# A change to a kernel

A Trainium2 kernel in Tile for eight cores. Each change is traced through the code before it is run; then its result is given, and at the end why.

## The reference

~~~python
import numpy as np
import jax
import jax.numpy as jnp
def _softmax(x, axis=-1):
    return jax.nn.softmax(x, axis=axis)
def _gelu(x):
    return jax.nn.gelu(x, approximate=True)
def _silu(x):
    return jax.nn.silu(x)
def _sigmoid(x):
    return jax.nn.sigmoid(x)
def _layernorm(x, axis=-1, eps=1e-05):
    m = jnp.mean(x, axis=axis, keepdims=True)
    v = jnp.var(x, axis=axis, keepdims=True)
    return (x - m) / jnp.sqrt(v + eps)
def _scatter_add(tgt, idx, src, axis=0):
    return tgt.at[idx].add(src)
def _segment_sum(src, seg, n):
    return jax.ops.segment_sum(src, seg, n)
kernel_name = 'mk_seq_postln_d1_jaxref_r8_9c6664'
def setup_float32(seed: int=0):
    np.random.seed(seed)
    _w = jnp.asarray
    def _L0_attn_setup():
        import jax, jax.numpy as jnp
        import numpy as np
        DIM = 128
        key = jax.random.key(0)
        kx, kw = jax.random.split(key)
        x = jax.random.normal(kx, (4, 256, DIM), dtype=jnp.float32)
        W_qkv = jax.random.normal(kw, (3 * DIM, DIM), dtype=jnp.float32) * DIM ** (-0.5)
        return {'x': x, 'W_qkv': W_qkv}
    _L0_attn_in = _L0_attn_setup()
    def _L0_ffn_setup():
        import jax, jax.numpy as jnp
        import numpy as np
        E, K, D, H = (8, 2, 128, 256)
        B, S = (1, 128)
        def _grouped_swiglu(x_sorted, counts, w1, w2, w3):
            if hasattr(jax.lax, 'ragged_dot'):
                gs = counts.astype(jnp.int32)
                h = jax.nn.silu(jax.lax.ragged_dot(x_sorted, w1, gs)) * jax.lax.ragged_dot(x_sorted, w3, gs)
                return jax.lax.ragged_dot(h, w2, gs)
            pos = jnp.arange(x_sorted.shape[0])
            eid = jnp.searchsorted(jnp.cumsum(counts), pos, side='right')
            out = jnp.zeros((x_sorted.shape[0], w2.shape[-1]), x_sorted.dtype)
            for e in range(w1.shape[0]):
                xm = jnp.where((eid == e)[:, None], x_sorted, 0.0)
                he = jax.nn.silu(xm @ w1[e]) * (xm @ w3[e])
                out = out + he @ w2[e]
            return out
        key = jax.random.key(0)
        k0, k1, k2, k3, k4 = jax.random.split(key, 5)
        sD = 1.0 / np.sqrt(D)
        sH = 1.0 / np.sqrt(H)
        return {'hidden_states': jax.random.normal(k0, (B, S, D), jnp.float32), 'gate_w': jax.random.normal(k1, (E, D), jnp.float32) * sD, 'w1': jax.random.normal(k2, (E, D, H), jnp.float32) * sD, 'w2': jax.random.normal(k3, (E, H, D), jnp.float32) * sH, 'w3': jax.random.normal(k4, (E, D, H), jnp.float32) * sD}
    _L0_ffn_in = _L0_ffn_setup()
    _d = {'L0_attn_x': _L0_attn_in['x'], 'L0_attn_W_qkv': _L0_attn_in['W_qkv'], 'L0_ffn_gate_w': _L0_ffn_in['gate_w'], 'L0_ffn_w1': _L0_ffn_in['w1'], 'L0_ffn_w2': _L0_ffn_in['w2'], 'L0_ffn_w3': _L0_ffn_in['w3']}
    _x0 = _d['L0_attn_x']
    _d['L0_attn_x'] = jax.random.normal(jax.random.fold_in(jax.random.key(0), 1), (32, 256, 128), dtype=_x0.dtype)
    del _x0
    return _d
def reference_float32(L0_attn_x, L0_attn_W_qkv, L0_ffn_gate_w, L0_ffn_w1, L0_ffn_w2, L0_ffn_w3):
    def _L0_attn_ref(x, W_qkv):
        import jax, jax.numpy as jnp
        import numpy as np
        DIM = 128
        qkv = jnp.einsum('bnd,ed->bne', x, W_qkv)
        B, N, _ = qkv.shape
        qkv = qkv.reshape(B, N, 3, DIM).transpose(2, 0, 1, 3)
        q, k, v = (qkv[0], qkv[1], qkv[2])
        scale = DIM ** (-0.5)
        attn = jnp.einsum('bnd,bmd->bnm', q * scale, k)
        attn = jax.nn.softmax(attn, axis=-1)
        out = jnp.einsum('bnm,bmd->bnd', attn, v)
        return out
    def _L0_ffn_ref(hidden_states, gate_w, w1, w2, w3):
        import jax, jax.numpy as jnp
        import numpy as np
        E, K, D, H = (8, 2, 128, 256)
        B, S = (1, 128)
        def _grouped_swiglu(x_sorted, counts, w1, w2, w3):
            if hasattr(jax.lax, 'ragged_dot'):
                gs = counts.astype(jnp.int32)
                h = jax.nn.silu(jax.lax.ragged_dot(x_sorted, w1, gs)) * jax.lax.ragged_dot(x_sorted, w3, gs)
                return jax.lax.ragged_dot(h, w2, gs)
            pos = jnp.arange(x_sorted.shape[0])
            eid = jnp.searchsorted(jnp.cumsum(counts), pos, side='right')
            out = jnp.zeros((x_sorted.shape[0], w2.shape[-1]), x_sorted.dtype)
            for e in range(w1.shape[0]):
                xm = jnp.where((eid == e)[:, None], x_sorted, 0.0)
                he = jax.nn.silu(xm @ w1[e]) * (xm @ w3[e])
                out = out + he @ w2[e]
            return out
        x = hidden_states.reshape(-1, D)
        N = x.shape[0]
        scores = jax.nn.softmax(x @ gate_w.T, axis=-1)
        top_scores, sel = jax.lax.top_k(scores, K)
        sel_flat = sel.T.reshape(-1)
        scores_flat = top_scores.T.reshape(-1)
        order = jnp.argsort(sel_flat, stable=True)
        tok_sorted = order % N
        scores_sorted = scores_flat[order]
        counts = jnp.bincount(sel_flat, length=E)
        x_sorted = x[tok_sorted]
        y = _grouped_swiglu(x_sorted, counts, w1, w2, w3)
        weighted = y * scores_sorted[:, None]
        out = jnp.zeros((N, D), x.dtype).at[tok_sorted].add(weighted)
        return out.reshape(hidden_states.shape)
    x = L0_attn_x
    x = _layernorm(x + _L0_attn_ref(x, L0_attn_W_qkv), axis=-1)
    x = _layernorm(x + _L0_ffn_ref(x, L0_ffn_gate_w, L0_ffn_w1, L0_ffn_w2, L0_ffn_w3), axis=-1)
    return x
_drawn_inputs = setup_float32
def setup_float32(seed=0):
    import zlib
    import numpy as np
    out = dict(_drawn_inputs(seed))
    spreads = {}
    factors = {}
    for name, (base, spread) in spreads.items():
        noise = np.random.default_rng([zlib.crc32(name.encode()), seed]).standard_normal(out[name].shape)
        drawn = base * np.exp(spread * noise) if base else spread * noise
        out[name] = jnp.asarray(drawn.astype(out[name].dtype))
    for name, factor in factors.items():
        out[name] = (out[name] * factor).astype(out[name].dtype)
    return out
def setup_inputs():
    return {k: jnp.asarray(v).astype(jnp.bfloat16) for k, v in setup_float32(0).items()}
def reference(**inputs):
    out = reference_float32(**{k: v.astype(jnp.float32) for k, v in inputs.items()})
    return jax.tree.map(lambda v: v.astype(jnp.bfloat16), out)
~~~

## The kernel

This version passes the check below. Lines that stand in the diff are not repeated here, as marked.

~~~python
from concourse import mybir
from concourse.libnrt import (
    TRN2_NUM_CORES_PER_NODE,
    PhysicalAddress,
    get_dma_mask_from_physical,
    logical_to_physical_core_id,
)
from concourse.kernels.custom_comms.operand import DstId, remote_transfer
BF = mybir.dt.bfloat16
F32 = mybir.dt.float32
ALU = mybir.AluOpType
ACTF = mybir.ActivationFunctionType
AX = mybir.AxisListType
NCORE = 8
P = 128
D = 128
H = 256
E = 8
B = 4
# ... lines 20 to 25 stand in the diff
    base = arm.logical - arm.logical % NCORE
    node4 = arm.node_id_4
    dst = logical_to_physical_core_id(base % TRN2_NUM_CORES_PER_NODE, node4, trn_type="TRN2")
    pa = PhysicalAddress.from_phys(dst)
    mask = get_dma_mask_from_physical(arm.pa.phys, dst)
    return DstId(rid=pa.rid, pnc=pa.pnc), mask
def kernel(tc, ins, outs):
    nc = tc.nc
# ... lines 34 to 55 stand in the diff
        nc.sync.dma_start(out=x_sb[:, 2:4], in_=xr[:, 2:4])
        nc.scalar.dma_start(out=gw_sb[:], in_=gw[:, :])
# ... lines 58 to 309 stand in the diff
                    to, mask = _route_to_rank0(arm)
                    for b in range(B):
                        cc.remote_dma_fused([
                            remote_transfer(
                                dst_ids=[to], dma_engine_mask=mask, remote_sem=cc.sems[b].sem,
                                src=y_sb[:, b].rearrange("p j d -> p (j d)"),
                                dst=recv[:, r - 1, b].rearrange("p j d -> p (j d)"),
                            )
                        ])
                else:
                    cc.wait_entry_barrier(synchronizes=[])
                    total = 0
                    for k in range(1, NCORE):
                        src = logical_to_physical_core_id(
                            (arm.logical + k) % TRN2_NUM_CORES_PER_NODE, arm.node_id_4, trn_type="TRN2"
                        )
                        total += bin(get_dma_mask_from_physical(src, arm.pa.phys)).count("1")
                    for b in range(B):
                        cc.wait_inc(cc.sems[b], total, acquire=[recv[:, :, b]])
                        nc.sync.dma_start(
                            out=outr[:, 0, b], in_=y_sb[:, b].rearrange("p j d -> p (j d)")
                        )
                        nc.sync.dma_start(
                            out=outr[:, 1:, b], in_=recv[:, :, b].rearrange("p r j d -> p r (j d)")
                        )
~~~

## The check

Each version is built for the chip and then run in the instruction-level simulator with its race detector on. The run must end, and the outputs must be finite and agree with the reference within bounds. A version can fail by a data race, a semaphore race, a deadlock, NaN or inf, wrong values, a read of memory that it has not written, or a refusal by the build. The simulator fills memory that was never written with NaN and refuses most reads of bytes that still belong to an earlier tile. Tile gives a tile its slot at its first write; tiles of one tag take their slots in the order in which the code first writes them, while other ready work may be reordered; a deadlock over slots is found when the kernel is built.

## Change 1, to the kernel above

~~~diff
--- before.py
+++ after.py
@@ -20,6 +20,73 @@
 J = 2
 T = P * J
 EPS = 1e-5
+class Plan:
+    LAT = {"PE": 200, "ACT": 170, "DVE": 130, "POOL": 110, "SP": 0}
+    def __init__(self, arrivals):
+        self.ops = []
+        self.writer = {}
+        self.readers = {}
+        self.arrivals = arrivals
+    def add(self, eng, dur, fn, r=(), w=(), prio=0, lat=None):
+        i = len(self.ops)
+        deps = set()
+        ready = 0
+        for k in r:
+            if k in self.writer:
+                deps.add(self.writer[k])
+            ready = max(ready, self.arrivals.get(k, 0))
+        for k in w:
+            if k in self.writer:
+                deps.add(self.writer[k])
+            deps.update(self.readers.get(k, ()))
+        deps.discard(i)
+        for k in r:
+            self.readers.setdefault(k, set()).add(i)
+        for k in w:
+            self.writer[k] = i
+            self.readers[k] = set()
+        self.ops.append((eng, dur, fn, sorted(deps), prio, self.LAT[eng] if lat is None else lat, ready))
+    def order(self):
+        n = len(self.ops)
+        start, done = [None] * n, [None] * n
+        free = {}
+        pend = [len(o[3]) for o in self.ops]
+        users = [[] for _ in range(n)]
+        for i, o in enumerate(self.ops):
+            for d in o[3]:
+                users[d].append(i)
+        avail = {}
+        at = [o[6] for o in self.ops]
+        for i in range(n):
+            if pend[i] == 0:
+                avail.setdefault(self.ops[i][0], set()).add(i)
+        seq = []
+        while len(seq) < n:
+            best = None
+            for eng, cand in avail.items():
+                f = free.get(eng, 0)
+                for i in cand:
+                    key = (max(f, at[i]), self.ops[i][4], i)
+                    if best is None or key < best:
+                        best = key
+            i = best[2]
+            eng, dur, _, _, _, lat, _ = self.ops[i]
+            start[i] = best[0]
+            free[eng] = best[0] + dur
+            done[i] = best[0] + dur
+            avail[eng].remove(i)
+            seq.append(i)
+            for u in users[i]:
+                pend[u] -= 1
+                same_pe = eng == "PE" and self.ops[u][0] == "PE"
+                at[u] = max(at[u], done[i] + (0 if same_pe else lat))
+                if pend[u] == 0:
+                    avail.setdefault(self.ops[u][0], set()).add(u)
+        return seq, start
+    def emit(self):
+        seq, _ = self.order()
+        for i in seq:
+            self.ops[i][2]()
 def input_shard_spec():
     return {"L0_attn_x": (("core_a", "core_b", "hbm"), None, None)}
 def _route_to_rank0(arm):
@@ -34,22 +101,60 @@
     x, wqkv, gw = ins["L0_attn_x"], ins["L0_attn_W_qkv"], ins["L0_ffn_gate_w"]
     w1, w2, w3 = ins["L0_ffn_w1"], ins["L0_ffn_w2"], ins["L0_ffn_w3"]
     out = outs[0]
+    V, S, G, PE = nc.vector, nc.scalar, nc.gpsimd, nc.tensor
     with (
         tc.sbuf_pool(name="const", bufs=1) as cp,
-        tc.sbuf_pool(name="att_sb", bufs=2) as ap,
-        tc.sbuf_pool(name="ffn_sb", bufs=4) as fp,
-        tc.psum_pool(name="ps_att", bufs=2) as pa_,
-        tc.psum_pool(name="ps_ffn", bufs=2) as pf,
+        tc.psum_pool(name="ps", bufs=1) as pp,
     ):
-        x_sb = cp.tile([P, B, J, D], BF, name="x_sb")
-        wq_sb = cp.tile([P, 3, D], BF, name="wq_sb")
-        gw_sb = cp.tile([E, D], BF, name="gw_sb")
-        w1_sb = cp.tile([P, E, H], BF, name="w1_sb")
-        w3_sb = cp.tile([P, E, H], BF, name="w3_sb")
-        w2_sb = cp.tile([P, E, 2, D], BF, name="w2_sb")
-        ident = cp.tile([P, P], BF, name="ident")
-        y_sb = cp.tile([P, B, J, D], BF, name="y_sb")
-        recv = cp.tile([P, NCORE - 1, B, J, D], BF, name="recv")
+        def sb(name, shape, dt=BF):
+            return cp.tile(shape, dt, name=name)
+        x_sb = sb("x_sb", [P, B, J, D])
+        wq_sb = sb("wq_sb", [P, 3, D])
+        gw_sb = sb("gw_sb", [E, D])
+        w1_sb = sb("w1_sb", [P, E, H])
+        w3_sb = sb("w3_sb", [P, E, H])
+        w2_sb = sb("w2_sb", [P, E, 2, D])
+        ident = sb("ident", [P, P])
+        y_sb = sb("y_sb", [P, B, J, D])
+        recv = sb("recv", [P, NCORE - 1, B, J, D])
+        mhalf = sb("mhalf", [P, J], F32)
+        A_sb = sb("A_sb", [P, D])
+        wvT = sb("wvT", [P, D])
+        gwT = sb("gwT", [P, E])
+        junk = sb("junk", [P, 1])
+        def each(name, shape, dt=BF):
+            return [sb(f"{name}{b}", shape, dt) for b in range(B)]
+        xT = each("xT", [P, J, P])
+        qT = each("qT", [P, J, P])
+        prob = each("prob", [P, J, T])
+        nmx = each("nmx", [P, J], F32)
+        ssum = each("ssum", [P, J], F32)
+        s2e = each("s2e", [P, J], F32)
+        vv = each("vv", [P, J, D])
+        xs = each("xs", [P, J, D])
+        x1 = each("x1", [P, J, D])
+        x1T = each("x1T", [P, J, P])
+        pT = each("pT", [P, J, J, P])
+        m8 = each("m8", [P, J, 8], F32)
+        sh = each("sh", [P, J, E], F32)
+        mask = each("mask", [P, J, E], F32)
+        th = each("th", [P, J, E], F32)
+        den = each("den", [P, J, E], F32)
+        rden = each("rden", [P, J, E], F32)
+        ex = each("ex", [P, J, E], F32)
+        exm = each("exm", [P, J, E], F32)
+        gs = each("gs", [P, J], F32)
+        rgs = each("rgs", [P, J], F32)
+        g = each("g", [P, J, E])
+        gT = each("gT", [4, 2, T])
+        gbc = each("gbc", [P, E, T])
+        xge = each("xge", [P, E, T])
+        NH = 6
+        hb = [sb(f"h{i}", [P, 2, T]) for i in range(NH)]
+        sl = [[sb(f"s{b}_{e}", [P, 2, T]) for e in range(E)] for b in range(B)]
+        bank = [pp.tile([P, 512], F32, name=f"bank{b}") for b in range(B)]
+        h1s = [pp.tile([P, 512], F32, name=f"h1s{i}") for i in range(2)]
+        h3s = [pp.tile([P, 512], F32, name=f"h3s{i}") for i in range(2)]
         xr = x.rearrange("b (p j) d -> p b j d", j=J)
         nc.sync.dma_start(out=x_sb[:, 0:2], in_=xr[:, 0:2])
         nc.scalar.dma_start(out=wq_sb[:], in_=wqkv.rearrange("(t e) d -> e t d", t=3))
@@ -58,252 +163,309 @@
         nc.sync.dma_start(out=w1_sb[:], in_=w1.rearrange("e d h -> d e h"))
         nc.sync.dma_start(out=w3_sb[:], in_=w3.rearrange("e d h -> d e h"))
         nc.sync.dma_start(out=w2_sb[:], in_=w2.rearrange("e (p c) d -> p e c d", c=2))
-        nc.gpsimd.memset(ident[:], 0.0)
-        nc.gpsimd.affine_select(
+        G.memset(ident[:], 0.0)
+        G.affine_select(
             out=ident[:], in_=ident[:], compare_op=ALU.not_equal, fill=1.0,
             base=0, pattern=[[-1, P]], channel_multiplier=1,
         )
-        mhalf = cp.tile([P, J], F32, name="mhalf")
-        nc.gpsimd.memset(mhalf[:], -0.5)
-        A_sb = cp.tile([P, D], BF, name="A_sb")
-        wvT = cp.tile([P, D], BF, name="wvT")
-        gwT = cp.tile([P, E], BF, name="gwT")
-        xT = cp.tile([P, B, J, P], BF, name="xT")
-        qT = cp.tile([P, B, J, P], BF, name="qT")
-        prob = cp.tile([P, B, J, T], BF, name="prob")
-        nmx = cp.tile([P, B, J], F32, name="nmx")
-        ssum = cp.tile([P, B, J], F32, name="ssum")
-        s2e = cp.tile([P, B, J], F32, name="s2e")
-        xs = cp.tile([P, B, J, D], BF, name="xs")
-        x1 = cp.tile([P, B, J, D], BF, name="x1")
-        x1T = cp.tile([P, B, J, P], BF, name="x1T")
-        def xpose(b):
-            t_ps = pa_.tile([P, J, P], BF, name="t_ps", tag="att")
+        G.memset(mhalf[:], -0.5)
+        pl = Plan({
+            "x0": 2400, "x1": 2400, "x2": 2600, "x3": 2600, "wq": 2400, "gw": 3200,
+            "w1": 5200, "w3": 6800, "w2": 8400,
+        })
+        add = pl.add
+        def lo_bf(b, n):
+            return bank[b][:, 0:n // 2].bitcast(BF)
+        def hi_bf(b, n):
+            return bank[b][:, 256:256 + n // 2].bitcast(BF)
+        def lo_f(b):
+            return bank[b][:, 0:256].rearrange("p (j d) -> p j d", j=J)
+        def hi_f(b):
+            return bank[b][:, 256:512].rearrange("p (j d) -> p j d", j=J)
+        def prep():
+            def f():
+                PE.matmul(h3s[0][:, 0:D], lhsT=wq_sb[:, 0], rhs=wq_sb[:, 1], start=True, stop=True)
+            add("PE", 107, f, r=["wq"], w=["h3_0"], prio=-10)
+            def f():
+                V.tensor_scalar(
+                    out=A_sb[:], in0=h3s[0][:, 0:D], scalar1=float(D) ** -0.5, scalar2=None, op0=ALU.mult
+                )
+            add("DVE", 190, f, r=["h3_0"], w=["A"], prio=-10)
+        def prep2():
+            wv_ps = h3s[1][:, 0:64].bitcast(BF)
+            gw_ps = h3s[1][:, 64:64 + E // 2].bitcast(BF)
+            def f():
+                PE.transpose(wv_ps, wq_sb[:, 2], ident[:])
+                PE.transpose(gw_ps, gw_sb[:], ident[:E, :E])
+            add("PE", 220, f, r=["wq", "gw"], w=["h3_1"], prio=30)
+            def f():
+                V.tensor_copy(out=wvT[:], in_=wv_ps)
+            add("DVE", 190, f, r=["h3_1"], w=["wvT"], prio=30)
+            def f():
+                V.tensor_copy(out=gwT[:], in_=gw_ps)
+            add("DVE", 65, f, r=["h3_1"], w=["gwT"], prio=130)
+        def attn_a(b, p0):
+            lo, hi, xb = f"lo{b}", f"hi{b}", f"x{b}"
+            t_ps = lo_bf(b, J * P).rearrange("p (j c) -> p j c", j=J)
+            def f():
+                for j in range(J):
+                    PE.transpose(t_ps[:, j], x_sb[:, b, j], ident[:])
+            add("PE", 214, f, r=[xb], w=[lo], prio=p0)
+            def f():
+                V.tensor_copy(out=xT[b][:], in_=t_ps)
+            add("DVE", 200, f, r=[lo], w=[f"xT{b}"], prio=p0)
+            def f():
+                PE.matmul(hi_f(b), lhsT=A_sb[:], rhs=xT[b][:], start=True, stop=True)
+            add("PE", 214, f, r=["A", f"xT{b}"], w=[hi], prio=p0)
+            def f():
+                S.copy(out=qT[b][:], in_=hi_f(b))
+            add("ACT", 264, f, r=[hi], w=[f"qT{b}"], prio=p0)
+            slot = (h1s + h3s)[b]
+            sk = ["h1_0", "h1_1", "h3_0", "h3_1"][b]
+            s_ps = slot[:].rearrange("p (j t) -> p j t", j=J)
+            def f():
+                for j in range(J):
+                    PE.matmul(s_ps[:, j], lhsT=qT[b][:, j], rhs=xT[b][:], start=True, stop=True)
+            add("PE", 428, f, r=[f"qT{b}", f"xT{b}"], w=[sk], prio=p0)
+            def f():
+                V.tensor_reduce(out=nmx[b][:], in_=s_ps, axis=AX.X, op=ALU.max, negate=True)
+            add("DVE", 598, f, r=[sk], w=[f"nmx{b}"], prio=p0)
             for j in range(J):
-                nc.tensor.transpose(t_ps[:, j], x_sb[:, b, j], ident[:])
-            nc.vector.tensor_copy(out=xT[:, b], in_=t_ps[:])
-        def prep_a():
-            a_ps = pa_.tile([P, D], F32, name="a_ps", tag="att")
-            nc.tensor.matmul(a_ps[:], lhsT=wq_sb[:, 0], rhs=wq_sb[:, 1], start=True, stop=True)
-            nc.vector.tensor_scalar(
-                out=A_sb[:], in0=a_ps[:], scalar1=float(D) ** -0.5, scalar2=None, op0=ALU.mult
-            )
-        def prep_w():
-            wv_ps = pa_.tile([P, D], BF, name="wv_ps", tag="att")
-            nc.tensor.transpose(wv_ps[:], wq_sb[:, 2], ident[:])
-            nc.vector.tensor_copy(out=wvT[:], in_=wv_ps[:])
-            gw_ps = pa_.tile([P, E], BF, name="gw_ps", tag="att")
-            nc.tensor.transpose(gw_ps[:], gw_sb[:], ident[:E, :E])
-            nc.vector.tensor_copy(out=gwT[:], in_=gw_ps[:])
-        def scores(b):
-            q_ps = pa_.tile([P, J, P], F32, name="q_ps", tag="att")
-            nc.tensor.matmul(q_ps[:], lhsT=A_sb[:], rhs=xT[:, b], start=True, stop=True)
-            nc.scalar.copy(out=qT[:, b], in_=q_ps[:])
-            s_ps = pf.tile([P, J, T], F32, name="s_ps", tag="h1" if b % 2 == 0 else "h3")
+                def f(j=j):
+                    S.activation(
+                        out=prob[b][:, j], in_=s_ps[:, j], func=ACTF.Exp,
+                        bias=nmx[b][:, j:j + 1], scale=1.0, accum_out=ssum[b][:, j:j + 1],
+                    )
+                add("ACT", 451, f, r=[sk, f"nmx{b}"], w=[f"prob{b}{j}", f"ssum{b}{j}"], prio=p0)
+        def attn_v(b, p0, on_act):
+            lo = f"lo{b}"
+            def f():
+                for j in range(J):
+                    PE.matmul(lo_f(b)[:, j], lhsT=xT[b][:, j], rhs=wvT[:], start=True, stop=True)
+            add("PE", 214, f, r=[f"xT{b}", "wvT"], w=[lo], prio=p0)
+            if on_act:
+                add("ACT", 264, lambda: S.copy(out=vv[b][:], in_=lo_f(b)), r=[lo], w=[f"v{b}"], prio=p0)
+            else:
+                add("DVE", 331, lambda: V.tensor_copy(out=vv[b][:], in_=lo_f(b)), r=[lo], w=[f"v{b}"], prio=p0)
+        def attn_b(b, p0):
+            lo, hi = f"lo{b}", f"hi{b}"
             for j in range(J):
-                nc.tensor.matmul(s_ps[:, j], lhsT=qT[:, b, j], rhs=xT[:, b], start=True, stop=True)
-            nc.vector.tensor_reduce(
-                out=nmx[:, b], in_=s_ps[:], axis=AX.X, op=ALU.max, negate=True
-            )
+                def f(j=j, eng=V if b == 0 else G):
+                    eng.tensor_scalar(
+                        out=xs[b][:, j], in0=x_sb[:, b, j], scalar1=ssum[b][:, j:j + 1], scalar2=None,
+                        op0=ALU.mult,
+                    )
+                add("DVE" if b == 0 else "POOL", 163 if b == 0 else 574, f,
+                    r=[f"ssum{b}{j}"], w=[f"xs{b}{j}"], prio=p0)
+            def f():
+                V.scalar_tensor_tensor(
+                    out=s2e[b][:], in0=ssum[b][:], scalar=EPS, in1=ssum[b][:], op0=ALU.mult, op1=ALU.mult
+                )
+            add("DVE", 71, f, r=[f"ssum{b}0", f"ssum{b}1"], w=[f"s2e{b}"], prio=p0)
+            pt_ps = hi_bf(b, 4 * P).rearrange("p (n m c) -> p n m c", m=J, n=J)
+            for nj in range(J):
+                def f(nj=nj):
+                    for mj in range(J):
+                        PE.transpose(pt_ps[:, nj, mj], prob[b][:, nj, mj * P:(mj + 1) * P], ident[:])
+                add("PE", 214, f, r=[f"prob{b}{nj}"], w=[hi if nj == 0 else f"hix{b}"], prio=p0)
+            if b == 0:
+                add("ACT", 264, lambda: S.copy(out=pT[b][:, 0], in_=pt_ps[:, 0]), r=[hi], w=[f"pT{b}0"], prio=p0)
+                add("DVE", 331, lambda: V.tensor_copy(out=pT[b][:, 1], in_=pt_ps[:, 1]),
+                    r=[f"hix{b}", hi], w=[f"pT{b}1"], prio=p0)
+            else:
+                add("ACT", 478, lambda: S.copy(out=pT[b][:], in_=pt_ps), r=[hi, f"hix{b}"],
+                    w=[f"pT{b}0", f"pT{b}1"], prio=p0)
+            def f():
+                PE.matmul(
+                    lo_f(b), lhsT=ident[:], rhs=xs[b][:], start=True, stop=False, skip_group_check=True
+                )
+                for nj in range(J):
+                    for mj in range(J):
+                        PE.matmul(
+                            lo_f(b)[:, nj], lhsT=pT[b][:, nj, mj], rhs=vv[b][:, mj],
+                            start=False, stop=(mj == J - 1), skip_group_check=True,
+                        )
+            add("PE", 640, f, r=[f"xs{b}0", f"xs{b}1", f"pT{b}0", f"pT{b}1", f"v{b}"], w=[lo], prio=p0)
+            ln(b, p0, "a", lo, lo_f(b), x1[b], s2e[b], [f"x10{b}", f"x11{b}"], b == 0)
+            t1_ps = hi_bf(b, J * P).rearrange("p (j c) -> p j c", j=J)
             for j in range(J):
-                nc.scalar.activation(
-                    out=prob[:, b, j], in_=s_ps[:, j], func=ACTF.Exp,
-                    bias=nmx[:, b, j:j + 1], scale=1.0, accum_out=ssum[:, b, j:j + 1],
-                )
+                def f(j=j):
+                    PE.transpose(t1_ps[:, j], x1[b][:, j], ident[:])
+                add("PE", 107, f, r=[f"x1{j}{b}"], w=[hi if j == 0 else f"hix{b}"], prio=p0)
+            add("ACT", 264, lambda: S.copy(out=x1T[b][:], in_=t1_ps), r=[hi, f"hix{b}"], w=[f"x1T{b}"], prio=p0)
+            l_ps = bank[b][:, 384:384 + J * E].rearrange("p (j e) -> p j e", j=J)
+            def f():
+                for j in range(J):
+                    PE.matmul(l_ps[:, j], lhsT=x1T[b][:, j], rhs=gwT[:], start=True, stop=True)
+            add("PE", 30, f, r=[f"x1T{b}", "gwT"], w=[hi, f"hix{b}"], prio=p0)
+            def f():
+                for j in range(J):
+                    V.max(out=m8[b][:, j], in_=l_ps[:, j])
+            add("DVE", 146, f, r=[hi], w=[f"m8{b}"], prio=p0)
+            def f():
+                V.tensor_tensor(
+                    out=sh[b][:], in0=l_ps, in1=m8[b][:, :, 0:1].to_broadcast([P, J, E]), op=ALU.subtract
+                )
+            add("DVE", 85, f, r=[hi, f"m8{b}"], w=[f"sh{b}"], prio=p0)
+            def f():
+                V.tensor_tensor(
+                    out=mask[b][:], in0=l_ps, in1=m8[b][:, :, 1:2].to_broadcast([P, J, E]), op=ALU.is_ge
+                )
+            add("DVE", 85, f, r=[hi, f"m8{b}"], w=[f"mask{b}"], prio=p0)
+            add("ACT", 107, lambda: S.activation(out=th[b][:], in_=sh[b][:], func=ACTF.Tanh, scale=0.5),
+                r=[f"sh{b}"], w=[f"th{b}"], prio=p0)
+            def f():
+                V.tensor_scalar(
+                    out=den[b][:], in0=th[b][:], scalar1=-1.0, scalar2=1.0, op0=ALU.mult, op1=ALU.add
+                )
+            add("DVE", 77, f, r=[f"th{b}"], w=[f"den{b}"], prio=p0)
+            add("DVE", 169, lambda: V.reciprocal(out=rden[b][:], in_=den[b][:]), r=[f"den{b}"], w=[f"rd{b}"], prio=p0)
+            def f():
+                V.scalar_tensor_tensor(
+                    out=ex[b][:], in0=th[b][:], scalar=1.0, in1=rden[b][:], op0=ALU.add, op1=ALU.mult
+                )
+            add("DVE", 85, f, r=[f"rd{b}", f"th{b}"], w=[f"ex{b}"], prio=p0)
+            add("DVE", 85, lambda: V.tensor_reduce(out=gs[b][:], in_=ex[b][:], axis=AX.X, op=ALU.add),
+                r=[f"ex{b}"], w=[f"gs{b}"], prio=p0)
+            add("DVE", 85, lambda: V.tensor_tensor(out=exm[b][:], in0=ex[b][:], in1=mask[b][:], op=ALU.mult),
+                r=[f"ex{b}", f"mask{b}"], w=[f"exm{b}"], prio=p0)
+            add("DVE", 81, lambda: V.reciprocal(out=rgs[b][:], in_=gs[b][:]), r=[f"gs{b}"], w=[f"rgs{b}"], prio=p0)
+            def f():
+                V.tensor_tensor(
+                    out=g[b][:], in0=exm[b][:], in1=rgs[b][:].unsqueeze(2).to_broadcast([P, J, E]), op=ALU.mult
+                )
+            add("DVE", 85, f, r=[f"exm{b}", f"rgs{b}"], w=[f"g{b}"], prio=p0)
+            nfast = 2 if b == 0 else 0
+            for q in range(nfast):
+                slot = h3s[q][:].rearrange("p (k j c) -> p k j c", k=2, j=J)
+                def f(q=q, slot=slot):
+                    for k in range(2):
+                        for j in range(J):
+                            PE.matmul(
+                                slot[:, k, j],
+                                lhsT=g[b][:, j, 2 * q + k:2 * q + k + 1].to_broadcast([P, P]),
+                                rhs=ident[:], start=True, stop=True,
+                            )
+                add("PE", 428, f, r=[f"g{b}"], w=[f"h3_{q}"], prio=p0)
+                def f(q=q, slot=slot):
+                    V.tensor_tensor(
+                        out=xge[b][:, 2 * q:2 * q + 2].rearrange("p k (j c) -> p k j c", j=J), in0=slot,
+                        in1=x1T[b][:].unsqueeze(1).to_broadcast([P, 2, J, P]), op=ALU.mult,
+                    )
+                add("DVE", 602, f, r=[f"h3_{q}", f"x1T{b}"], w=[f"xg{b}{2 * q}", f"xg{b}{2 * q + 1}"], prio=p0)
+            g_ps = lo_bf(b, 4 * P)[0:4].rearrange("e (k j c) -> e k j c", k=2, j=J)
+            def f():
+                for k in range(2):
+                    for j in range(J):
+                        PE.transpose(g_ps[:, k, j], g[b][:, j, k::2], ident[:])
+            add("PE", 428, f, r=[f"g{b}"], w=[lo, f"gps{b}"], prio=p0)
+            add("DVE", 331, lambda: V.tensor_copy(out=gT[b][:], in_=g_ps.rearrange("e k j p -> e k (j p)")),
+                r=[lo], w=[f"gT{b}"], prio=p0)
+            for q in range(nfast, 4):
+                def f(q=q):
+                    nc.sync.dma_start(
+                        out=gbc[b][:, 2 * q:2 * q + 2].rearrange("p k t -> p (k t)"),
+                        in_=gT[b][q:q + 1].rearrange("o k t -> o (k t)").unsqueeze(1).to_broadcast([1, P, 2 * T]),
+                    )
+                add("SP", 560, f, r=[f"gT{b}"], w=[f"gbc{b}{q}"], prio=p0, lat=2000)
+                def f(q=q):
+                    G.tensor_tensor(
+                        out=xge[b][:, 2 * q:2 * q + 2], in0=gbc[b][:, 2 * q:2 * q + 2],
+                        in1=x1T[b][:].rearrange("d j p -> d (j p)").unsqueeze(1).to_broadcast([P, 2, T]),
+                        op=ALU.mult,
+                    )
+                add("POOL", 1107, f, r=[f"gbc{b}{q}", f"x1T{b}"], w=[f"xg{b}{2 * q}", f"xg{b}{2 * q + 1}"],
+                    prio=1000 + b * 80 + q)
+        def ln(b, p0, nm, src_key, src, dst, eps_ap, dst_keys, split):
+            st = sb(f"st{nm}{b}", [P, 6], F32)
+            v = sb(f"lv{nm}{b}", [P, J], F32)
+            rs = sb(f"rs{nm}{b}", [P, J], F32)
+            nb = sb(f"nb{nm}{b}", [P, J], F32)
+            k = f"{nm}{b}"
+            add("DVE", 331, lambda: V.bn_stats(out=st[:], in_=src.rearrange("p j d -> p d j")),
+                r=[src_key], w=["st" + k], prio=p0)
+            if eps_ap is None:
+                add("DVE", 71, lambda: V.tensor_scalar(
+                    out=v[:], in0=st[:, 2::3], scalar1=1.0 / D, scalar2=EPS, op0=ALU.mult, op1=ALU.add
+                ), r=["st" + k], w=["v" + k], prio=p0)
+            else:
+                add("DVE", 71, lambda: V.scalar_tensor_tensor(
+                    out=v[:], in0=st[:, 2::3], scalar=1.0 / D, in1=eps_ap[:], op0=ALU.mult, op1=ALU.add
+                ), r=["st" + k, f"s2e{b}"], w=["v" + k], prio=p0)
+            add("POOL", 664, lambda: G.tensor_tensor(out=rs[:], in0=v[:], in1=mhalf[:], op=ALU.pow),
+                r=["v" + k], w=["rs" + k], prio=p0)
+            js = slice(1, 2) if split else slice(0, 2)
+            add("DVE", 71, lambda: V.scalar_tensor_tensor(
+                out=nb[:, js], in0=st[:, 1 + 3 * js.start::3], scalar=-1.0, in1=rs[:, js], op0=ALU.mult, op1=ALU.mult
+            ), r=["st" + k, "rs" + k], w=["nb" + k], prio=p0)
             for j in range(J):
-                nc.gpsimd.tensor_scalar(
-                    out=xs[:, b, j], in0=x_sb[:, b, j], scalar1=ssum[:, b, j:j + 1], scalar2=None,
-                    op0=ALU.mult,
-                )
-            nc.vector.scalar_tensor_tensor(
-                out=s2e[:, b], in0=ssum[:, b], scalar=EPS, in1=ssum[:, b], op0=ALU.mult, op1=ALU.mult
-            )
-        def stats(src, eps_ap):
-            st = ap.tile([P, 6], F32, name="st")
-            v = ap.tile([P, J], F32, name="vv")
-            nc.vector.bn_stats(out=st[:], in_=src[:].rearrange("p j d -> p d j"))
-            if eps_ap is None:
-                nc.vector.tensor_scalar(
-                    out=v[:], in0=st[:, 2::3], scalar1=1.0 / D, scalar2=EPS, op0=ALU.mult, op1=ALU.add
-                )
-            else:
-                nc.vector.scalar_tensor_tensor(
-                    out=v[:], in0=st[:, 2::3], scalar=1.0 / D, in1=eps_ap, op0=ALU.mult, op1=ALU.add
-                )
-            return st, v
-        def rsqrt_pool(v):
-            rs = ap.tile([P, J], F32, name="rs")
-            nc.gpsimd.tensor_tensor(out=rs[:], in0=v[:], in1=mhalf[:], op=ALU.pow)
-            return rs
-        def rsqrt_newton(v):
-            rs = ap.tile([P, J], F32, name="rsn")
-            t = ap.tile([P, J], F32, name="rst")
-            nc.vector.tensor_scalar(
-                out=rs[:].bitcast(mybir.dt.int32), in0=v[:].bitcast(mybir.dt.int32),
-                scalar1=-0.5, scalar2=1597463007.0, op0=ALU.mult, op1=ALU.add,
-            )
-            for _ in range(3):
-                nc.vector.tensor_tensor(out=t[:], in0=rs[:], in1=rs[:], op=ALU.mult)
-                nc.vector.scalar_tensor_tensor(
-                    out=t[:], in0=t[:], scalar=-0.5, in1=v[:], op0=ALU.mult, op1=ALU.mult
-                )
-                nc.vector.scalar_tensor_tensor(
-                    out=rs[:], in0=t[:], scalar=1.5, in1=rs[:], op0=ALU.add, op1=ALU.mult
-                )
-            return rs
-        xg = {}
-        def attend(b):
-            pt_ps = pa_.tile([P, J, J, P], BF, name="pt_ps", tag="att")
-            for mj in range(J):
-                for nj in range(J):
-                    nc.tensor.transpose(
-                        pt_ps[:, mj, nj], prob[:, b, nj, mj * P:(mj + 1) * P], ident[:]
-                    )
-            pT = ap.tile([P, J, J, P], BF, name="pT")
-            nc.scalar.copy(out=pT[:], in_=pt_ps[:])
-            v_ps = pa_.tile([P, J, D], F32, name="v_ps", tag="att")
-            for mj in range(J):
-                nc.tensor.matmul(v_ps[:, mj], lhsT=xT[:, b, mj], rhs=wvT[:], start=True, stop=True)
-            v = ap.tile([P, J, D], BF, name="v")
-            nc.vector.tensor_copy(out=v[:], in_=v_ps[:])
-            o_ps = pa_.tile([P, J, D], F32, name="o_ps", tag="att")
-            nc.tensor.matmul(
-                o_ps[:], lhsT=ident[:], rhs=xs[:, b], start=True, stop=False, skip_group_check=True
-            )
-            for nj in range(J):
-                for mj in range(J):
-                    nc.tensor.matmul(
-                        o_ps[:, nj], lhsT=pT[:, mj, nj], rhs=v[:, mj],
-                        start=False, stop=(mj == J - 1), skip_group_check=True,
-                    )
-            st, vv = stats(o_ps, s2e[:, b])
-            rs = rsqrt_pool(vv)
-            for j in range(J):
-                nc.vector.tensor_scalar(
-                    out=x1[:, b, j], in0=o_ps[:, j], scalar1=st[:, 3 * j + 1:3 * j + 2],
-                    scalar2=rs[:, j:j + 1], op0=ALU.subtract, op1=ALU.mult,
-                )
-            t_ps = pa_.tile([P, J, P], BF, name="t1_ps", tag="att")
-            for j in range(J):
-                nc.tensor.transpose(t_ps[:, j], x1[:, b, j], ident[:])
-            nc.scalar.copy(out=x1T[:, b], in_=t_ps[:])
-            l_ps = pa_.tile([P, J, E], F32, name="l_ps", tag="att")
-            for j in range(J):
-                nc.tensor.matmul(l_ps[:, j], lhsT=x1T[:, b, j], rhs=gwT[:], start=True, stop=True)
-            m8 = ap.tile([P, J, 8], F32, name="m8")
-            for j in range(J):
-                nc.vector.max(out=m8[:, j], in_=l_ps[:, j])
-            sh = ap.tile([P, J, E], F32, name="sh")
-            nc.vector.tensor_tensor(
-                out=sh[:], in0=l_ps[:], in1=m8[:, :, 0:1].to_broadcast([P, J, E]), op=ALU.subtract
-            )
-            mask = ap.tile([P, J, E], F32, name="mask")
-            nc.vector.tensor_tensor(
-                out=mask[:], in0=l_ps[:], in1=m8[:, :, 1:2].to_broadcast([P, J, E]), op=ALU.is_ge
-            )
-            th = ap.tile([P, J, E], F32, name="th")
-            nc.scalar.activation(out=th[:], in_=sh[:], func=ACTF.Tanh, scale=0.5)
-            den = ap.tile([P, J, E], F32, name="den")
-            nc.vector.tensor_scalar(
-                out=den[:], in0=th[:], scalar1=-1.0, scalar2=1.0, op0=ALU.mult, op1=ALU.add
-            )
-            nc.vector.reciprocal(out=den[:], in_=den[:])
-            ex = ap.tile([P, J, E], F32, name="ex")
-            nc.vector.scalar_tensor_tensor(
-                out=ex[:], in0=th[:], scalar=1.0, in1=den[:], op0=ALU.add, op1=ALU.mult
-            )
-            gs = ap.tile([P, J], F32, name="gs")
-            nc.vector.tensor_reduce(out=gs[:], in_=ex[:], axis=AX.X, op=ALU.add)
-            nc.vector.reciprocal(out=gs[:], in_=gs[:])
-            nc.vector.tensor_tensor(out=ex[:], in0=ex[:], in1=mask[:], op=ALU.mult)
-            g = ap.tile([P, J, E], BF, name="g")
-            nc.vector.tensor_tensor(
-                out=g[:], in0=ex[:], in1=gs[:].unsqueeze(2).to_broadcast([P, J, E]), op=ALU.mult
-            )
-            g_ps = pa_.tile([E, J, P], BF, name="g_ps", tag="att")
-            for j in range(J):
-                nc.tensor.transpose(g_ps[:, j], g[:, j], ident[:])
-            gT = ap.tile([E, T], BF, name="gT")
-            nc.vector.tensor_copy(out=gT[:], in_=g_ps[:].rearrange("e j p -> e (j p)"))
-            gbc = ap.tile([P, E, T], BF, name="gbc")
+                if split and j == 0:
+                    add("DVE", 319, lambda: V.tensor_scalar(
+                        out=dst[:, 0], in0=src[:, 0], scalar1=st[:, 1:2],
+                        scalar2=rs[:, 0:1], op0=ALU.subtract, op1=ALU.mult,
+                    ), r=["st" + k, "rs" + k, src_key], w=[dst_keys[0]], prio=p0)
+                else:
+                    add("ACT", 344, lambda j=j: S.activation(
+                        out=dst[:, j], in_=src[:, j], func=ACTF.Identity,
+                        scale=rs[:, j:j + 1], bias=nb[:, j:j + 1],
+                    ), r=["nb" + k, "rs" + k, src_key], w=[dst_keys[j]], prio=p0)
+        def ffn(b):
+            hi = f"hi{b}"
+            add("PE", 131, lambda: PE.matmul(
+                hi_f(b), lhsT=ident[:], rhs=x1[b][:], start=True, stop=False, skip_group_check=True
+            ), r=[f"x10{b}", f"x11{b}", f"gps{b}"], w=[hi, f"hix{b}"], prio=1000 + b * 80)
             for e in range(E):
-                nc.sync.dma_start(
-                    out=gbc[:, e], in_=gT[e:e + 1, :].unsqueeze(1).to_broadcast([1, P, T])
-                )
-            xge = ap.tile([P, E, T], BF, name="xge")
-            xg[b] = xge
-            for e in range(0, E, 2):
-                nc.gpsimd.tensor_tensor(
-                    out=xge[:, e:e + 2], in0=gbc[:, e:e + 2],
-                    in1=x1T[:, b].rearrange("d j p -> d (j p)").unsqueeze(1).to_broadcast([P, 2, T]),
-                    op=ALU.mult,
-                )
-        def ffn(b):
-            f_ps = pf.tile([P, J, D], F32, name="f_ps", tag="fo")
-            nc.tensor.matmul(
-                f_ps[:], lhsT=ident[:], rhs=x1[:, b], start=True, stop=False, skip_group_check=True
-            )
-            for e in range(E):
-                h1 = pf.tile([P, 2, T], F32, name="h1_ps", tag="h1")
-                for c in range(2):
-                    nc.tensor.matmul(
-                        h1[:, c], lhsT=w1_sb[:, e, c::2], rhs=x1T[:, b], start=True, stop=True
-                    )
-                s = fp.tile([P, 2, T], BF, name="s", bufs=16)
-                nc.scalar.activation(out=s[:], in_=h1[:], func=ACTF.Silu)
-                h3 = pf.tile([P, 2, T], F32, name="h3_ps", tag="h3")
-                for c in range(2):
-                    nc.tensor.matmul(
-                        h3[:, c], lhsT=w3_sb[:, e, c::2], rhs=xg[b][:, e], start=True, stop=True
-                    )
-                h = fp.tile([P, 2, T], BF, name="h", bufs=4)
-                nc.vector.tensor_tensor(out=h[:], in0=h3[:], in1=s[:], op=ALU.mult)
-                for j in range(J):
+                i = b * E + e
+                pr = 1000 + i * 10
+                h1 = h1s[i % 2][:].rearrange("p (c t) -> p c t", c=2)
+                h3 = h3s[i % 2][:].rearrange("p (c t) -> p c t", c=2)
+                h = hb[i % NH]
+                x1f = x1T[b][:].rearrange("d j p -> d (j p)")
+                def f(e=e, h1=h1, x1f=x1f):
                     for c in range(2):
-                        nc.tensor.matmul(
-                            f_ps[:, j], lhsT=h[:, c, j * P:(j + 1) * P], rhs=w2_sb[:, e, c],
-                            start=False, stop=(e == E - 1 and c == 1), skip_group_check=True,
-                        )
-            st, vv = stats(f_ps, None)
-            rs = rsqrt_newton(vv) if b >= 2 else rsqrt_pool(vv)
-            if b == B - 1:
-                for j in range(J):
-                    nc.vector.tensor_scalar(
-                        out=y_sb[:, b, j], in0=f_ps[:, j], scalar1=st[:, 3 * j + 1:3 * j + 2],
-                        scalar2=rs[:, j:j + 1], op0=ALU.subtract, op1=ALU.mult,
-                    )
-            else:
-                nb = ap.tile([P, J], F32, name="nb")
-                nc.vector.scalar_tensor_tensor(
-                    out=nb[:], in0=st[:, 1::3], scalar=-1.0, in1=rs[:], op0=ALU.mult, op1=ALU.mult
-                )
-                for j in range(J):
-                    nc.scalar.activation(
-                        out=y_sb[:, b, j], in_=f_ps[:, j], func=ACTF.Identity,
-                        scale=rs[:, j:j + 1], bias=nb[:, j:j + 1],
-                    )
+                        PE.matmul(h1[:, c], lhsT=w1_sb[:, e, c::2], rhs=x1f, start=True, stop=True)
+                add("PE", 262, f, r=[f"x1T{b}", "w1"], w=[f"h1_{i % 2}"], prio=pr + 15)
+                add("ACT", 478, lambda e=e, h1=h1: S.activation(out=sl[b][e][:], in_=h1, func=ACTF.Silu),
+                    r=[f"h1_{i % 2}", "silu"], w=[f"s{b}{e}"], prio=pr + 15)
+                def f(e=e, h3=h3):
+                    for c in range(2):
+                        PE.matmul(h3[:, c], lhsT=w3_sb[:, e, c::2], rhs=xge[b][:, e], start=True, stop=True)
+                add("PE", 262, f, r=[f"xg{b}{e}", "w3"], w=[f"h3_{i % 2}"], prio=pr)
+                add("DVE", 602, lambda e=e, h3=h3, h=h: V.tensor_tensor(
+                    out=h[:], in0=h3, in1=sl[b][e][:], op=ALU.mult
+                ), r=[f"h3_{i % 2}", f"s{b}{e}"], w=[f"h{i % NH}"], prio=pr)
+                def f(e=e, h=h):
+                    for j in range(J):
+                        for c in range(2):
+                            PE.matmul(
+                                hi_f(b)[:, j], lhsT=h[:, c, j * P:(j + 1) * P], rhs=w2_sb[:, e, c],
+                                start=False, stop=(e == E - 1 and c == 1), skip_group_check=True,
+                            )
+                add("PE", 264, f, r=[f"h{i % NH}", "w2"], w=[hi], prio=pr)
+            last = b == B - 1
+            ln(b, 0 if last else 1000 + (8 * b + 16) * 10, "f", hi, hi_f(b), y_sb[:, b], None,
+               [f"y0{b}", f"y1{b}"], last)
+        prep()
+        attn_a(0, 0)
+        attn_a(1, 100)
+        prep2()
+        attn_v(0, 40, False)
+        attn_a(2, 200)
+        attn_a(3, 300)
+        for b in range(1, B):
+            attn_v(b, 100 * b, b >= 2)
+        add("ACT", 1283, lambda: S.activation(out=junk[:], in_=ssum[3][:, 1:2], func=ACTF.Silu),
+            r=["ssum31"], w=["silu"], prio=301)
+        for b in range(B):
+            attn_b(b, 100 * b + 5)
+        for b in range(B):
+            ffn(b)
         outr = out.rearrange("(r b) (p j) d -> p r b (j d)", r=NCORE, j=J)
         with tc.collective(
             replica_groups=[list(range(NCORE))], shared_outs=[recv[:]], sems=B
         ) as cc:
-            xpose(0)
-            prep_a()
-            scores(0)
-            xpose(1)
-            scores(1)
-            prep_w()
-            attend(0)
-            xpose(2)
-            scores(2)
-            xpose(3)
-            scores(3)
-            attend(1)
-            ffn(0)
-            attend(2)
-            ffn(1)
-            attend(3)
-            ffn(2)
-            ffn(3)
+            with tc.manual_schedule():
+                pl.emit()
             for arm in tc.SwitchCoreId([mybir.EngineType.Pool, mybir.EngineType.SP]):
                 r = arm.logical % NCORE
                 if r != 0:
~~~

### Trace

1. Hunks in order.
 - Class `Plan`: a list scheduler at trace time; `add` derives dependencies from string keys, `order` picks a sequence, `emit` calls the closures.
 - Pools: one SBUF pool and one PSUM pool, `bufs=1`; per-batch tiles through `each`; `bank0..3`, `h1s0..1`, `h3s0..1`.
 - `prep`, `prep2`, `attn_a`, `attn_v`, `attn_b`, `ln`, `ffn`: the old stages as plan entries. `bank[b]` holds a low half (columns 0:256) and a high half (256:512).
 - The gate broadcast: `gT` is [4, 2, T], four DMAs per batch; batch 0 does experts 0..3 by PE.
 - `tc.manual_schedule()` around `pl.emit()` inside the collective. The tail is unchanged.

2. Space. PSUM: 4+2+2 tiles of 512 fp32 = 2 KiB each, 8 banks, exactly the 8 that the Trainium skill's PSUM page gives. SBUF per partition: weights, x, y and recv about 32 KiB; per batch about 14.5 KiB, so 58 KiB; `sl` 32 KiB; `hb` 6 KiB. That is near 130 KiB of about 208. Each name is distinct (`s0_0`, `sh0`, `sta0`, `lva0`, `h0`, `h1s0`), so no slot is shared and no slot cycle can form.

3. Does `order` keep dependencies? An op enters `avail` only when `pend[u] == 0`, which falls only as each dependency is put in `seq`. Dependencies point to earlier indices, so `seq` is topological. Tile then synchronises the emitted order from actual accesses, bank by bank. The remaining danger is a key that fails to name an overlap, letting emission invert a true dependency.

4. Keys on the high half. `q` matmul writes `hi0` and the `qT` copy reads it. Transpose `nj=0` writes `hi0`, so it follows that copy. Transpose `nj=1` writes only `hix0`, which has no earlier writer: could it precede the `qT` copy? It reads `prob01`, which needs the scores, which need `qT0`. Ordered transitively.
 Next `t1_ps` takes floats 256:384, all inside the `nj=0` region; `j=1` carries `hix0` only. It needs `x110`, which needs `lo0` from the attention group, which reads `pT00` and `pT01`. Both copies are already emitted.
 `l_ps` at 384:400 writes both keys; `m8`, `sh` and `mask` read `hi`, and `ffn` writes `hi`, so it waits for them.

5. Keys on the low half. For b=0: x transposes, `xT` copy, V matmul, `v` copy, attention accumulation, LN reads, then `g_ps`, each through `lo0`. `g_ps` cannot overwrite the sums while the normalisation reads them, because every LN reader lists `src_key`.

6. Accumulation bits. The PSUM page says a first matmul clears bits over the whole bank for the quadrants written. Could a start in one half break a group in the other? The attention group in `lo` is five matmuls emitted by one closure, with nothing between them. The FFN group in `hi` stays open across eight experts; the later writer to that bank would be the `g` transposes. The line `r=[f"x10{b}", f"x11{b}", f"gps{b}"]` places the start after them. All later lo writers are exhausted. Both starting identity matmuls cover all 256 columns, so `start=False` adds to set bits.

7. FFN rotation. i=0 uses `h1_0`, `h3_0`, `h0`; i=6 returns to `h0`; i=31 uses `h1_1`, `h3_1`, `h1`. The multiply into `h` depends on the previous PE reader of that key. `h3_0` passes through prep, scores(2), the q=0 broadcast and i=0, in add order, each write depending on the prior readers. Key `h1` (buffer) differs from `h1_1` (bank), and `x1` (arrival) from `x10{b}`. Each expert writes `hi`, so experts keep order and `stop` at e=7 is last.

8. Closures. `f` is redefined repeatedly, but `add` stores the object; loop values are bound by defaults (`j=j`, `e=e`, `q=q`, `slot=slot`). `mask` is rebound by `to, mask = _route_to_rank0(arm)`; would that corrupt the gate mask? `pl.emit()` has already run all closures.

9. Gate layout. `g[:, j, k::2]` gives rows q for expert 2q+k, so `gT[q]` holds experts 2q, 2q+1, matching `gbc[:, 2q:2q+2]`. For b=0, lhsT repeats one gate column and rhs is identity, so out[m, n] = g[n], columns (k, j, c), matching `x1T`. Experts 0..3 of `xge[0]` come from DVE, 4..7 from GpSimd; the unwritten part of `gbc[0]` is never read. The zero-step stationary operand lies in the column step range that the TensorE page states for fast weight load.

10. Attention values. `pt_ps[:, nj, mj]` is prob[n, m] transposed to [m, n]; `lhsT=pT[b][:, nj, mj]` with `rhs=vv[b][:, mj]` yields rows n. The layout swap is consistent on write and read.

11. LN. `st` has mean at 1 and 4, scaled variance at 2 and 5. With split, `js` is 1:2 and `4::3` is one element, so nb[:,1] is written and only j=1 uses it. Without split both are written. `dst_keys` give `x10b`, `x11b`, matching f"x1{j}{b}".

12. Legality. GpSimd touches only SBUF: `xs`, `pow`, the `xge` products, which suits its lack of a PSUM port. Each DVE op has at most one PSUM tensor: `sh` takes `l_ps` and `m8`; the products take `h3` and SBUF. Transposes write BF views of bf16 inputs at even, 4-byte-aligned runs. The warming Silu reads `ssum[3][:, 1:2]` after `ssum31`; `junk` has no reader. `silu` only orders.

13. Bank collisions: PE on `lo0` while ACT reads `hi0`? The plan's keys do not exclude it, but Tile serialises two engines on one bank of a tensor, and the emission order is acyclic, so this costs time only.

14. Tail. `y_sb[:, b]` is written inside the plan before the switch arms are traced; the sends and the waits on `cc.sems[b]` are unchanged.

15. No fault follows from these steps. The riskiest access is the FFN group in the high half beside the gate transposes in the same bank; `gps{b}` in the read list closes it. Remaining doubt lies in builder acceptance of the broadcast stationary operand and the bitcast PSUM views. The forecast is a pass.

Verdict before the run: it passes the check (chance of passing: 82 in 100).

### Result

The version passed the check.

## Why change 1 passed

A near version gave wrong values:

~~~text
AssertionError: relative error 6.154497e-01 > 2e-2
assert 0.6154497242550735 < 0.02
~~~

From that version to this one:

~~~diff
--- before.py
+++ after.py
@@ -359,5 +359,5 @@
                     for j in range(J):
                         PE.transpose(g_ps[:, k, j], g[b][:, j, k::2], ident[:])
-            add("PE", 428, f, r=[f"g{b}"], w=[lo], prio=p0)
+            add("PE", 428, f, r=[f"g{b}"], w=[lo, f"gps{b}"], prio=p0)
             add("DVE", 331, lambda: V.tensor_copy(out=gT[b][:], in_=g_ps.rearrange("e k j p -> e k (j p)")),
                 r=[lo], w=[f"gT{b}"], prio=p0)
@@ -414,5 +414,5 @@
             add("PE", 131, lambda: PE.matmul(
                 hi_f(b), lhsT=ident[:], rhs=x1[b][:], start=True, stop=False, skip_group_check=True
-            ), r=[f"x10{b}", f"x11{b}"], w=[hi, f"hix{b}"], prio=1000 + b * 80)
+            ), r=[f"x10{b}", f"x11{b}", f"gps{b}"], w=[hi, f"hix{b}"], prio=1000 + b * 80)
             for e in range(E):
                 i = b * E + e
~~~

Each `bank[b]` is one PSUM bank shared by two halves. The FFN group in the high half begins with `start=True, stop=False` and stays open over eight experts, while the gate transposes write `g_ps` in the low half of the same bank. The PSUM skill page decides the case: a PE transpose of 2-byte elements, whatever its flag, clears the bank's written-bits as `first_mm` does, in the quadrants it touches. With M=4 that is partitions 0 to 31. A transpose emitted after the group's first matmul would make the next `start=False` matmul overwrite instead of add on those partitions.

The string keys treat `lo` and `hi` as separate, so only an extra key orders the two. The transposes now write `gps{b}` and the opening matmul reads it: `r=[f"x10{b}", f"x11{b}", f"gps{b}"]`. No PE write to the low half of that bank is left after it.

The near version lacks exactly this key in both places. Its opening matmul waited only for `x10{b}`, `x11{b}` and, through its writes of `hi{b}` and `hix{b}`, the last users of the high half (`l_ps`, `m8`, `sh`, `mask`), all of which come before `g{b}`. The message gives only a relative error of 6.154497e-01 and no location; that the lost term is x1 on those partitions is likely, since the residual enters only through that matmul.

On a chip. No chip run of this version is shown, and a pass in the simulator leaves that open.

The trace in hindsight. Step 6 decided it: it asked whether a start in one half breaks a group in the other and closed it with the `gps{b}` read. Step 15 names the same access.

Step 1 is false in "four DMAs per batch": with `nfast = 2 if b == 0 else 0`, the loop `for q in range(nfast, 4):` issues only two for batch 0. Nothing in the verdict rests on it.

Step 2 is slightly low in its per-batch sum, "about 14.5 KiB, so 58 KiB". The large bf16 tiles alone are `xT`, `qT`, `vv`, `xs`, `x1`, `x1T` at 512 bytes each, `prob`, `pT` and `gT` at 1024 each, `gbc` and `xge` at 4096 each: 14336 bytes. The small tiles add 680, giving 15016 bytes, about 14.7 KiB, so about 58.7 KiB; the conclusion is unaffected.

The result settles step 15's doubt about builder acceptance of the broadcast stationary operand and bitcast views.

To carry over. When a hand-ordered PE schedule keeps an accumulation group open in half of a PSUM bank, check that every transpose or starting matmul into the other half is ordered before the group opens or after it ends.
